# A change to a kernel

A Trainium2 kernel in raw Bass. Each change is traced through the code before it is run; then its result is given, and at the end why.

## The inputs

The reference program's inputs, by name, type and shape:

~~~text
L0_attn_x: float32 [4, 1024, 256]
L0_attn_Wq: float32 [256, 256]
L0_attn_bq: float32 [256]
L0_attn_Wk: float32 [256, 64]
L0_attn_bk: float32 [64]
L0_attn_Wv: float32 [256, 64]
L0_attn_bv: float32 [64]
L0_attn_Wc: float32 [64, 64]
L0_attn_We: float32 [64, 64]
L0_attn_Wo: float32 [256, 256]
L0_attn_bo: float32 [256]
L0_attn_gamma: float32 [256]
L0_attn_beta: float32 [256]
L0_ffn_W_r: float32 [256, 256]
L0_ffn_W_k: float32 [256, 256]
L0_ffn_W_v: float32 [256, 256]
L0_ffn_mu_r: float32 [256]
L0_ffn_mu_k: float32 [256]
~~~

## The kernel

This version passes the check below. Parts that the changes do not touch are left out, as marked.

~~~python
from contextlib import ExitStack
import numpy as np
import concourse.bass as bass
from concourse import mybir
P = 128
ALU = mybir.AluOpType
ACT = mybir.ActivationFunctionType
F32 = mybir.dt.float32
F32R = mybir.dt.float32r
AX_X = mybir.AxisListType.X
LN_EPS = 1e-5
DEN_EPS = 1e-6
def build(nc, x, wq, bq, wk, bk, wv, bv, wc, we, wo, bo, gamma, beta, w_r, w_k, w_v, mu_r, mu_k, out):
    NB, S, D = x.shape
    NC = S // P
    KD = D // P
    G, HD = 4, 16
    KV = G * HD
    HALF = P // 2
    T = NB * P
    XBUF, SLOTS = 3, 6
# ... lines 22 to 24 left out
    with ExitStack() as ctx:
        def sb(name, *shape):
            return ctx.enter_context(nc.sbuf_tensor(name, [P, *shape], F32))
        def pair(name, *shape):
            return [sb(f"{name}{i}", *shape) for i in range(2)]
        def sem(name):
            return ctx.enter_context(nc.semaphore(name))
        def bank(name, *shape):
            return ctx.enter_context(nc.psum_tensor(name, [P, *shape], F32))
        def flat(t):
            names = "abcd"[:len(t.shape) - 1]
            return t[:] if len(names) == 1 else t[:].rearrange(f"p {' '.join(names)} -> p ({' '.join(names)})")
# ... lines 37 to 41 left out
        ps_y = bank("ps_y", 512)
        x0, x1, x2 = bank("ps_x0", 512), bank("ps_x1", 512), bank("ps_x2", 512)
        z0, z1, z2, z3 = (ps_z[:, g, :] for g in range(G))
# ... lines 45 to 50 left out
        neg_one, neg_half, ln_eps = sb("neg_one", NB), sb("neg_half", NB), sb("ln_eps", NB)
        wait_carrier = sb("wait_carrier", 1)
        wc_in, we_in, bkv_col = sb("wc_in", 64), sb("we_in", 64), sb("bkv_col", 2)
        wcT, cewe = sb("wcT", 64), sb("cewe", KV)
# ... lines 55 to 58 left out
        wq_sb, wo_sb = sb("wq_sb", KD, 2, P), sb("wo_sb", 2, D)
# ... lines 60 to 62 left out
        x2_tok = [sb(f"x2_tok{i}", NB, D) for i in range(3)]
        stats0, mv0, rstd0, neg_mean0, nbias0 = sb("stats0", NB, 6), sb("mv0", NB, 2), sb("rstd0", NB), sb("neg_mean0", NB), sb("nbias0", NB)
        aT = sb("aT", KD, T)
        eq, qf = sb("eq", 2, T), pair("qf", 2, T)
        kb, ek, kf = sb("kb", NB, KV), sb("ek", NB, KV), sb("kf", NB, G, 2, HD)
        v_half, v_pad = sb("v_half", NB, 2, KV), pair("v_pad", NB, 2, G, 2, HD)
# ... lines 69 to 79 left out
        aT_p, wq_p = ([ctx.enter_context(nc.sbuf_tensor(f"{name}_{part}", [P, *shape], F32R)) for part in ("high", "low")]
# ... lines 81 to 83 left out
        s_aTh, s_aTl, wq_split = sem("aT_high"), sem("aT_low"), sem("wq_split")
# ... lines 85 to 89 left out
        stats2, mv2, rstd2, neg_mean2, nbias2 = sb("stats2", NB, 6), sb("mv2", NB, 2), sb("rstd2", NB), sb("neg_mean2", NB), sb("nbias2", NB)
        zT, dz = sb("zT", KD, NB, P + 1), sb("dz", KD, NB, P)
# ... lines 92 to 95 left out
        wkvT, bkv_lhs = view(k_act, 0, 2, D), view(k_act, 2 * D, 2, P)
# ... lines 97 to 99 left out
        wq_ready, out_stored, x_loaded = sem("wq_ready"), [sem(f"out_stored{i}") for i in range(2)], [sem(f"x_loaded{i}") for i in range(XBUF)]
        pool_link, pool_const, dve_const, bias_lhs = sem("pool_link"), sem("pool_const"), sem("dve_const"), sem("bias_lhs")
        prep_ps, prep_sb, ffn_w_ps, ffn_w_sb = sem("prep_ps"), sem("prep_sb"), sem("ffn_weights_ps"), sem("ffn_weights_ready")
        s_st0, s_rs0, s_nb0, s_a, s_xb, s_ab = (
            sem("stats0_done"), sem("rstd0_done"), sem("nbias0_ready"), sem("a_ready"), sem("xbeta_ready"), sem("abo_ready"))
        s_aT_ps, s_aT, s_q_ps, s_nq, s_eq, s_qf = (
            sem("aT_ps"), sem("aT_ready"), sem("q_ps"), sem("negq"), sem("expq"), sem("qf_ready"))
        s_kv_ps, s_kv, s_ek, s_ekm, s_kf, s_vh, s_vp = (
# ... lines 108 to 112 left out
        s_sc, s_pr, s_o, s_oT = sem("scores_ps"), sem("probs_ready"), sem("o_ps"), sem("oT_ready")
        s_y_ps, s_y, s_st1, s_rs1, s_t, s_x2 = (
            sem("y_ps"), sem("y_ready"), sem("stats1_done"), sem("rstd1_done"), sem("t_ready"), sem("x2_ready"))
        s_st2, s_rs2, s_nb2, s_z = sem("stats2_done"), sem("rstd2_done"), sem("nbias2_ready"), sem("z_ready")
        s_zT_ps, s_zcar, s_zT, s_dz, s_xk, s_xr = (
# ... lines 118 to 124 left out
        LAST = NC - 1
# ... lines 126 to 134 left out
        row_loads = [(dst[:], v.partition_broadcast(P)) for v, dst in ((bo, bo_bc), (beta, beta_bc), (gamma, gamma_bc))]
        row_loads += [(wo_sb[32 * g:32 * g + 32, :, :], wo[64 * g:64 * g + 64, :].rearrange("(a m) n -> m a n", a=2))
                      for g in range(G)]
# ... lines 138 to 144 stand in the diff
            def load(n):
                if n >= XBUF:
                    sp.wait_ge(s_xb, n - XBUF + 1)
# ... lines 148 to 179 left out
        def _(pool):
            PL = nc.gpsimd
# ... lines 182 to 186 left out
            def rstd(dst, mv, done, value):
                PL.tensor_tensor(dst[:], mv[:, :, 1], ln_eps[:], ALU.add).then_inc(done, 1)
                pool.wait_ge(done, value)
                PL.tensor_tensor(dst[:], dst[:], neg_half[:], ALU.pow).then_inc(done, 1)
            def scale_and_bias(n, mv, neg_mean, dst, nbias, stats_done, done, bias_done):
                pool.wait_ge(stats_done, 8 * n + 8)
                PL.tensor_tensor(neg_mean[:], mv[:, :, 0], neg_one[:], ALU.mult).then_inc(bias_done, 1)
# ... lines 194 to 206 left out
            def scale_residual(m):
                for b in range(NB + 1):
                    if b < NB:
                        pool.wait_ge(s_n1, b + 1)
                        PL.tensor_tensor(y_tok[:, b, :], y_tok[:, b, :], gamma_bc[:], ALU.mult).then_inc(s_t, 1)
                    if b:
                        pool.wait_ge(s_t, b)
                        PL.tensor_tensor(x2_tok[m % 3][:, b - 1, :], y_tok[:, b - 1, :], xb_tok[m % 2][:, b - 1, :],
                                         ALU.add).then_inc(s_x2, 1)
            def second_norm(m):
                if m >= 1:
                    pool.wait_ge(s_z, 4 * m)
                scale_and_bias(m, mv2, neg_mean2, rstd2, nbias2, s_st2, s_rs2, s_nb2)
            def add_bo(n):
# ... lines 221 to 223 left out
                PL.tensor_tensor(abo_tok[n % 2][:], a_tok[n % 2][:], bo_bc[:].unsqueeze(1).to_broadcast([P, NB, D]),
                                 ALU.add).then_inc(s_ab, 1)
            def add_beta(n):
                if n >= 2:
                    pool.wait_ge(s_x2, 4 * n - 4)
                pool.wait_ge(x_loaded[n % XBUF], x_value(n))
                PL.tensor_tensor(xb_tok[n % 2][:], x_in[n % XBUF][:], beta_bc[:].unsqueeze(1).to_broadcast([P, NB, D]),
                                 ALU.add).then_inc(s_xb, 1)
            def denominator_terms(n):
# ... lines 233 to 236 left out
                PL.tensor_tensor(prod[:], qf[n % 2][:], flat(ksum[n % 2]).unsqueeze(1).to_broadcast([P, 2, T]),
                                 ALU.mult).then_inc(s_prod, 1)
            def token_difference(m):
                for k in range(KD):
                    pool.wait_ge(s_zT, 2 * m + k + 1)
                    if m >= 1:
                        pool.wait_ge(s_xr, 2 * m - 1 + k)
                    PL.tensor_tensor(dz[:, k], zT[:, k, :, 1:P + 1], zT[:, k, :, 0:P], ALU.subtract).then_inc(s_dz, 1)
            def finish(m):
                for i in range(2):
# ... lines 247 to 249 left out
                    PL.tensor_tensor(out_tok[:, 2 * i:2 * i + 2, :], tanh_r[:, i].rearrange("p (b d) -> p b d", b=2),
                                     x2_tok[m % 3][:, 2 * i:2 * i + 2, :], ALU.add).then_inc(s_out, 1)
            def step(c):
                n, m, f = c + 1, c - 1, c - 2
                if f >= 0:
# ... lines 255 to 262 stand in the diff
                    add_beta(n)
                    denominator_terms(n)
                    second_norm(m)
                else:
# ... lines 267 to 269 left out
                    else:
                        pool.wait_ge(s_kf, 2 * n + 2)
# ... lines 272 to 285 stand in the diff
                if f >= 0:
                    finish(f)
            def finale(c):
                m, f = c - 1, c - 2
                token_difference(f)
                first_norm(m)
# ... lines 292 to 298 stand in the diff
                    pool.wait_ge(s_gl, 2 * i + 1)
                    pool.wait_ge(out_stored[i], 16 * c)
                    PL.tensor_tensor(out_tok[:, 2 * i, :], tanh_r[:, i, 0:D], x2_tok[c % 3][:, 2 * i, :],
                                     ALU.add).then_inc(s_lastp, 1)
            link(PL.memset(ident[:], 0.0))
            link(PL.affine_select(out=ident[:], in_=ident[:], compare_op=ALU.not_equal, fill=1.0, base=0,
# ... lines 305 to 312 left out
            PL.memset(neg_half[:], -0.5).then_inc(pool_const, 1)
            pool.wait_ge(pool_const, 1)
            for h in range(2):
                rows = slice(2 * h, 2 * h + 2)
                pool.wait_ge(s_var, h + 1)
                PL.tensor_tensor(rstd0[:, rows], rstd0[:, rows], neg_half[:, rows], ALU.pow).then_inc(s_rs0, 1)
            PL.tensor_tensor(neg_mean0[:], mv0[:, :, 0], neg_one[:], ALU.mult).then_inc(s_nb0, 1)
            pool.wait_ge(s_rs0, 2)
            pool.wait_ge(s_nb0, 1)
            PL.tensor_tensor(nbias0[:], neg_mean0[:], rstd0[:], ALU.mult).then_inc(s_nb0, 1)
# ... lines 323 to 329 left out
            for b in range(NB):
                rows = head_rows[32 * b:32 * b + 32, :, :].rearrange("p a (n d) -> p a n d", d=HD)
                last = PL.affine_select(out=rows, in_=rows, compare_op=ALU.not_equal, fill=1.0, base=0,
                                        pattern=[[-8, 2], [-1, 8], [0, HD]], channel_multiplier=1)
                if b < NB - 1:
                    link(last)
            last.then_inc(pool_const, 1)
# ... lines 337 to 342 stand in the diff
            add_beta(0)
            for c in range(LAST):
                step(c)
            finale(LAST)
        @block.tensor
        def _(pe):
            mm, tr = nc.tensor.matmul, nc.tensor.transpose
# ... lines 350 to 357 left out
            def keys_values(n):
                pe.wait_ge(s_aT, 2 * n + 2)
                for b in range(NB):
                    for k in range(KD):
                        last = mm(x0[:, b * P:(b + 1) * P], aT[:, k, b * P:(b + 1) * P], wkv_sb[:, k, :],
                                  start=(k == 0), stop=(k == KD - 1))
                last.then_inc(s_kv_ps, 1)
            def queries(n, a, bk_):
                for k in range(KD):
# ... lines 367 to 377 stand in the diff
            def keys_transposed(n):
                pe.wait_ge(s_kf, 2 * n + 2)
                if n >= 1:
                    pe.wait_ge(s_kd, n)
                for b in range(NB):
                    last = tr(x2[:, b * P:(b + 1) * P], kf[:, b, :, :, :], ident[:])
                last.then_inc(s_kT_ps, 1)
# ... lines 385 to 400 left out
            def spread_reciprocals(n, banks):
                pe.wait_ge(s_rden, n + 1)
                for a in range(2):
                    for b in range(NB):
                        rows = slice(32 * b, 32 * b + 32)
                        last = mm(banks[b][:, a * P:(a + 1) * P], head_rows[rows, a, :], rden[rows, :],
                                  start=True, stop=True, skip_group_check=True)
                last.then_inc(s_rb_ps, 1)
            def scores(c, b):
                if b == 0:
                    pe.wait_ge(s_kT, 2 * c + 2)
                    pe.wait_ge(s_qf, 2 * c + 2)
                    if c:
                        pe.wait_ge(s_pr, 8 * c)
                elif b == 1:
                    pe.wait_ge(s_rb, c + 1)
                else:
                    pe.wait_ge(s_pr, 8 * c + 2 * b)
                for u in range(2):
                    for g in range(G):
                        rows, t0 = slice(32 * g, 32 * g + 32), b * P + HALF * u
# ... lines 422 to 425 left out
            def outputs(c, b):
# ... lines 427 to 432 left out
                for u in range(2):
                    slot, t0 = (2 * c + u) % SLOTS, b * P + HALF * u
                    for g in range(G):
                        rows = slice(32 * g, 32 * g + 32)
# ... lines 437 to 451 left out
            def transpose_z(m, bk0, bk1):
                for b in range(NB):
                    pe.wait_ge(s_z, 4 * m + b + 1)
                    for k, bk_ in ((0, bk0), (1, bk1)):
                        last = tr(bk_[:, b * P:(b + 1) * P], z_tok[:, b, k * P:(k + 1) * P], ident[:])
                        if b == NB - 1:
                            last.then_inc(s_zT_ps, 1)
# ... lines 459 to 482 left out
            def mix_v(m, i, bk_):
                pe.wait_ge(s_ka, 2 * m + 2)
                for b in (2 * i, 2 * i + 1):
                    for k in range(KD):
                        last = mm(bk_[:, (b % 2) * D:(b % 2 + 1) * D], k_act[:, k, b * P:(b + 1) * P], wvT[:, k, :],
                                  start=(k == 0), stop=(k == KD - 1))
                last.then_inc(s_v_ps, 1)
            def mix_v_parts(m, i, bk_):
                pe.wait_ge(s_kah, ka_value(m))
                for b in (2 * i, 2 * i + 1):
                    out = bk_[:, (b % 2) * D:(b % 2 + 1) * D]
                    for k in range(KD):
                        for part in range(2):
                            mm(out, ka_p[0][:, k, b * P:(b + 1) * P], wv_p[part][:, k, :], start=(k == 0 and part == 0), stop=False)
                    if b == 0:
                        pe.wait_ge(s_kal, ka_value(m))
                    for k in range(KD):
                        last = mm(out, ka_p[1][:, k, b * P:(b + 1) * P], wv_p[0][:, k, :], start=False, stop=(k == KD - 1))
                last.then_inc(s_v_ps, 1)
# ... lines 502 to 521 left out
            def step(c):
# ... lines 523 to 531 left out
                if f >= 0:
                    pe.wait_ge(s_pr, 8 * c + 2)
                    spread_reciprocals(c, (z0, z1, z2, z3))
                    transpose_a(n, 1, (s_zT, 2 * f + 1))
                    pe.wait_ge(s_zT, 2 * f + 2)
                    out_projection(m, 0, x1)
                else:
# ... lines 539 to 546 left out
                    pe.wait_ge(s_pr, 8 * c + 2)
                    spread_reciprocals(c, (z0, z1, z2, z3))
                if m >= 0:
                    pe.wait_ge(s_aT, 2 * n + 1)
# ... lines 551 to 553 left out
                else:
                    keys_values(n)
                    scores(c, 1)
                middle_of_step(c, n, m, f)
            def first_full_step(c, n, m):
                transpose_a(n, 0, (s_kT, 2 * c + 2))
                transpose_a(n, 1, (s_den, c + 1))
# ... lines 561 to 570 stand in the diff
            def middle_of_step(c, n, m, f):
                if f >= 0:
                    pe.wait_ge(s_y, 2 * m + (1 if f else 2))
                    mix_r(f, 0, x1)
                    pe.wait_ge(s_y, 2 * m + 2)
                    mix_r(f, 1, x2)
# ... lines 577 to 597 stand in the diff
                elif m >= 0:
                    pe.wait_ge(s_y, 2 * m + 2)
                keys_transposed(n)
# ... lines 601 to 631 left out
            def finale(c):
# ... lines 633 to 635 left out
                pe.wait_ge(s_pr, 8 * c + 2)
# ... lines 637 to 647 left out
                pe.wait_ge(s_zT, 2 * f + 2)
# ... lines 649 to 654 left out
                pe.wait_ge(s_zT, 2 * f + 2)
# ... lines 656 to 663 left out
                mix_k(m, 0, z0)
                pe.wait_ge(s_rl, 2 * f + 2)
                mix_k(m, 1, z1)
                pe.wait_ge(s_th, 2 * f + 1)
                mix_r(m, 0, z2)
# ... lines 669 to 679 stand in the diff
                mix_k(c, 1, z1)
                pe.wait_ge(s_th, 2 * m + 1)
                pe.wait_ge(wr_split, 2)
                mix_r_parts(0, z2)
                pe.wait_ge(s_th, 2 * m + 2)
                mix_r_parts(1, z3)
# ... lines 686 to 699 left out
            pe.wait_ge(prep_sb, 1)
            mm(z0[0:64, 128:128 + KV], wcT[0:64, :], we_in[0:64, :], start=True, stop=True).then_inc(prep_ps, 1)
            keep_busy(3)
            for b in range(NB):
                pe.wait_ge(s_a, b + 1)
                for k, bk_ in ((0, x2), (1, x0)):
# ... lines 706 to 716 stand in the diff
                          start=True, stop=True)
            last.then_inc(prep_ps, 1)
            keep_busy(3)
            pe.wait_ge(prep_sb, 3)
            keys_values(0)
            pe.wait_ge(wq_ready, 1)
# ... lines 723 to 725 left out
            pe.wait_ge(s_kv, 2)
# ... lines 727 to 737 left out
        def _(act):
            AC = nc.scalar
            def copy(dst, src, **kw):
                return AC.activation(dst, src, ACT.Copy, **kw)
            def a_out(n, k):
# ... lines 743 to 745 left out
                copy(aT[:, k, :], (x2, x0)[k][:, :]).then_inc(s_aT, 1)
            def keys(n):
                act.wait_ge(s_kv, 2 * n + 1)
                if n >= 1:
                    act.wait_ge(s_kf, 2 * n)
                AC.activation(ek[:], kb[:], ACT.Exp).then_inc(s_ek, 1)
                act.wait_ge(s_kv, 2 * n + 2)
                copy(v_half[0:HALF, :, 0, :], v_half[0:HALF, :, 1, :]).then_inc(s_vh, 1)
            def queries(n, a, bk_):
                act.wait_ge(s_q_ps, 2 * n + a + 1)
                if n >= 1:
                    act.wait_ge(s_qf, 2 * n - 1 + a)
                AC.activation(eq[:, a, :], bk_[:, :], ACT.Relu, bias=neg_bq[:, a:a + 1], scale=-1.0).then_inc(s_nq, 1)
                act.wait_ge(s_nq, 2 * n + a + 1)
                AC.activation(eq[:, a, :], eq[:, a, :], ACT.Exp, scale=-1.0).then_inc(s_eq, 1)
            def values(n):
                act.wait_ge(s_kv, 2 * n + 2)
# ... lines 763 to 769 left out
            def double_keys(n):
                act.wait_ge(s_kf, 2 * n + 2)
                copy(kf[:, :, :, 1, :], kf[:, :, :, 0, :]).then_inc(s_kd, 1)
            def state_blocks(n):
                act.wait_ge(s_tail, n + 1)
                for u in range(2):
                    for j in range(2):
                        copy(state[:, (2 * n + 1 + u) % SLOTS, :, j, :], tail[n % 2][:, :, u, :],
                             scale=row_mask[:, j:j + 1]).then_inc(s_state, 1)
            def keys_transposed(n):
                act.wait_ge(s_ks, 4 * n + 4)
                if n >= 2:
                    act.wait_ge(s_sc, 8 * n - 8)
                for j in range(2):
                    copy(kfT[n % 2][:, :, j, :], x2[:, :].rearrange("p (r s) -> p r s", s=HALF),
                         scale=row_mask[:, j:j + 1]).then_inc(s_kT, 1)
            def reciprocals(n):
                act.wait_ge(s_rb_ps, n + 1)
# ... lines 788 to 800 stand in the diff
                act.wait_ge(s_nb1, 2 * m + 2)
                for b in range(NB):
                    AC.activation(y_tok[:, b, :], y_tok[:, b, :], ACT.Identity, bias=nbias1[:, b:b + 1],
                                  scale=rstd1[:, b:b + 1]).then_inc(s_n1, 1)
            def normalise_z(m):
                act.wait_ge(s_nb2, 2 * m + 2)
# ... lines 807 to 812 stand in the diff
                if m >= 1:
                    act.wait_ge(s_xr, 2 * m)
                copy(zT[:, :, :, 0], zT[:, :, :, P]).then_inc(s_zcar, 1)
                act.wait_ge(s_zcar, m + 1)
                for k, bk_ in ((0, bk0), (1, bk1)):
                    act.wait_ge(s_zT_ps, 2 * m + k + 1)
                    copy(zT[:, k, :, 1:P + 1], bk_[:, :].rearrange("p (b t) -> p b t", b=NB)).then_inc(s_zT, 1)
            def channel_k(m, n, bk_, parts=False):
                act.wait_ge(s_k_ps, 2 * m + n + 1)
                if m >= 1:
                    act.wait_ge(s_v_ps, 2 * m)
                AC.activation(k_act[:, n, :], bk_[:, :], ACT.Relu).then_inc(s_rl, 1)
                act.wait_ge(s_rl, 2 * m + n + 1)
                AC.activation(k_act[:, n, :], k_act[:, n, :], ACT.Square).then_inc(s_ka, 1)
                if parts:
                    act.wait_ge(s_ka, 2 * m + n + 1)
                    copy(ka_p[0][:, n, :], k_act[:, n, :]).then_inc(s_kah, 1)
# ... lines 830 to 834 left out
            def step(c):
# ... lines 836 to 839 left out
                if f >= 1:
                    reciprocals(c)
                a_out(n, 1)
                if f == 0:
                    normalise_z(0)
                    shift_z(0, x0, x2)
# ... lines 846 to 867 stand in the diff
                    gate_r(f, 1, x2)
# ... lines 869 to 882 stand in the diff
                    act.wait_ge(ffn_w_sb, 3)
                    copy(flat(wv_p[0]), flat(wvT)).then_inc(wv_split, 1)
                if m >= 1:
                    normalise_z(m)
            def finale(c):
                m, f = c - 1, c - 2
                reciprocals(c)
                shift_z(f, x1, x2)
                channel_k(f, 0, z0)
                channel_k(f, 1, z1)
                normalise_z(m)
# ... lines 894 to 901 stand in the diff
                gate_r(m, 1, z3)
                for k in range(KD):
                    act.wait_ge(s_xr, 2 * c + k + 1)
                    copy(xr_p[0][:, k, :], xr[:, k].rearrange("p b t -> p (b t)")).then_inc(s_xrh, 1)
                channel_k(c, 0, z0, True)
                channel_k(c, 1, z1, True)
# ... lines 908 to 916 left out
            copy(wkvT[0:64, :, :].rearrange("p i n -> p (i n)"), z1[0:64, :]).then_inc(prep_sb, 1)
            act.wait_ge(prep_ps, 2)
            copy(cewe[0:64, :], z0[0:64, 128:128 + KV]).then_inc(prep_sb, 1)
            act.wait_ge(q_in, Q_IN)
            for k in range(KD):
                last = copy(wq_sb[:, k, :, :].rearrange("p a (g m) -> p a g m", g=G),
                            wq_in[:, k, :].rearrange("p (g a m) -> p a g m", g=G, a=2))
            last.then_inc(wq_ready, 1)
            a_out(0, 0)
            a_out(0, 1)
# ... lines 927 to 934 stand in the diff
            act.wait_ge(s_ks, 4)
            for j in range(2):
                copy(kfT[0][:, :, j, :], x2[:, :].rearrange("p (r s) -> p r s", s=HALF),
                     scale=row_mask[:, j:j + 1]).then_inc(s_kT, 1)
            values(0)
            state_blocks(0)
            act.wait_ge(pool_const, 3)
            for c in range(LAST):
                step(c)
            finale(LAST)
        @block.vector
        def _(dve):
            V = nc.vector
# ... lines 948 to 957 stand in the diff
                if n >= 1:
# ... lines 959 to 973 stand in the diff
                dve.wait_ge(s_ekm, n + 1)
                for j in range(1 if n else 2):
                    V.scalar_tensor_tensor(out=kf[:, :, :, j, :], in0=kb[:].rearrange("p b (g d) -> p b g d", d=HD),
                                           scalar=1.0, in1=ek[:].rearrange("p b (g d) -> p b g d", d=HD),
                                           op0=ALU.add, op1=ALU.max).then_inc(s_kf, 2 if n else 1)
            def queries(n, a, bk_):
                dve.wait_ge(s_eq, 2 * n + a + 1)
                V.scalar_tensor_tensor(out=qf[n % 2][:, a, :], in0=bk_[:, :], scalar=bq_1[:, a:a + 1],
                                       in1=eq[:, a, :], op0=ALU.add, op1=ALU.max).then_inc(s_qf, 1)
            def key_sums(n):
# ... lines 984 to 986 left out
                for b in range(NB):
                    before = ksum[(n - 1) % 2][:, b, P - 1:P] if n else 0.0
                    V.tensor_tensor_scan(ksum[n % 2][:, b, :], ones[:], x2[:, b * P:(b + 1) * P], before,
                                         ALU.mult, ALU.add).then_inc(s_ks, 1)
            def states(n):
                dve.wait_ge(s_dS_ps, n + 1)
                V.tensor_tensor(tail[n % 2][:], x0[:, 0:NB * 2 * HD].rearrange("p (b u d) -> p b u d", b=NB, u=2),
                                tail[(n - 1) % 2][:, :, 1:2, :].to_broadcast([P, NB, 2, HD]), ALU.add).then_inc(s_tail, 1)
            def reciprocal(n):
# ... lines 996 to 998 left out
                V.tensor_scalar(rden[:], x0[:, 0:P], DEN_EPS, None, ALU.add).then_inc(s_den, 1)
                dve.wait_ge(s_den, n + 1)
                V.reciprocal(rden[:], rden[:]).then_inc(s_rden, 1)
            def prepare_denominators():
                dve.wait_ge(s_ks, 4)
                dve.wait_ge(s_qf, 2)
                V.tensor_tensor(prod[:], qf[0][:], flat(ksum[0]).unsqueeze(1).to_broadcast([P, 2, T]),
                                ALU.mult).then_inc(s_prod, 1)
            def mask(c, b):
# ... lines 1008 to 1010 left out
                V.tensor_tensor(probs[b % 2][:].rearrange("p g (r s) -> p g r s", s=HALF),
                                ps_z[:, :, 0:2 * P].rearrange("p g (r s) -> p g r s", s=HALF),
                                causal[:].unsqueeze(1).unsqueeze(1).to_broadcast([P, G, 4, HALF]),
                                ALU.mult).then_inc(s_pr, 2)
            def divide(c, b):
# ... lines 1016 to 1021 left out
                V.tensor_tensor(oT[c % 2][:, :, b, :].rearrange("p a (u s) -> p a u s", u=2),
                                ps_y[:, off:off + 2 * P].rearrange("p (u a s) -> p a u s", u=2, a=2),
                                rden_bc[c % 2][:, b, :, :].rearrange("p a (u s) -> p a u s", u=2), ALU.mult).then_inc(s_oT, 1)
            def add_residual(m, i, bk_):
                if i == 0:
                    dve.wait_ge(s_ab, m + 1)
                    if m >= 1:
                        dve.wait_ge(s_x2, 4 * m)
                        dve.wait_ge(s_rs1, 2 * m)
                dve.wait_ge(s_y_ps, 2 * m + i + 1)
                V.tensor_tensor(y_tok[:, 2 * i:2 * i + 2, :], bk_[:, :].rearrange("p (b d) -> p b d", b=2),
                                abo_tok[m % 2][:, 2 * i:2 * i + 2, :], ALU.add).then_inc(s_y, 1)
                dve.wait_ge(s_y, 2 * m + i + 1)
                row_stats(y_tok, stats1, s_st1, 8 * m, (2 * i, 2 * i + 1))
                if i == 1:
                    row_means(stats1, mv1, s_st1, 8 * m)
            def centre(m):
                dve.wait_ge(s_st1, 8 * m + 8)
# ... lines 1040 to 1052 stand in the diff
            def second_stats(m, rows=range(NB)):
                if m >= 1:
                    dve.wait_ge(s_nb2, 2 * m)
                dve.wait_ge(s_x2, 4 * m + rows[-1] + 1)
                row_stats(x2_tok[m % 3], stats2, s_st2, 8 * m, rows)
                if rows[-1] == NB - 1:
                    row_means(stats2, mv2, s_st2, 8 * m)
            def token_shift(m, k, dst, mu, done, read):
                if m >= 1:
                    dve.wait_ge(read, 2 * m)
# ... lines 1063 to 1072 stand in the diff
                dve.wait_ge(s_v_ps, 2 * m + i + 1)
                V.scalar_tensor_tensor(out=tanh_r[:, i, :], in0=tanh_r[:, i, :], scalar=1.0, in1=bk_[:, :],
                                       op0=ALU.add, op1=ALU.mult).then_inc(s_gt, 1)
            def step(c):
# ... lines 1077 to 1082 left out
                    norm_x(n + 1)
                if f < 0:
                    short_step(c, n, m)
# ... lines 1086 to 1094 stand in the diff
                mask(c, 1)
                keys_values(n)
                centre(m)
                key_features(n)
                low_a(n)
                second_residual(m)
# ... lines 1101 to 1112 left out
                low_part(f, 0)
                low_part(f, 1)
                reciprocal(n)
                divide(c, 3)
                gate(f, 0, x1)
# ... lines 1118 to 1124 stand in the diff
                if m >= 1:
                    dve.wait_ge(s_v_ps, 2 * m)
                V.tensor_tensor(ka_p[1][:, n, :], k_act[:, n, :], ka_p[0][:, n, :].bitcast(F32), ALU.subtract).then_inc(s_kal, 1)
            def short_step(c, n, m):
                if m >= 0:
                    low_a(n)
                    add_residual(m, 0, x1)
                    add_residual(m, 1, x2)
# ... lines 1133 to 1140 stand in the diff
                queries(n, 0, x0)
                if m >= 0:
                    second_stats(m, (0, 1))
                queries(n, 1, x1)
# ... lines 1145 to 1154 left out
            def finale(c):
# ... lines 1156 to 1171 left out
                add_residual(c, 0, x2)
                add_residual(c, 1, x0)
                token_shift(f, 0, *for_r)
                token_shift(f, 1, *for_r)
                centre(c)
                token_shift(m, 0, *for_k)
# ... lines 1178 to 1190 stand in the diff
                    dve.wait_ge(s_xrh, k + 1)
                    V.tensor_tensor(xr_p[1][:, k, :], xr[:, k].rearrange("p b t -> p (b t)"), xr_p[0][:, k, :].bitcast(F32),
                                    ALU.subtract).then_inc(s_xrl, 1)
                gate(m, 0, x1)
                gate(m, 1, ps_y)
                low_part(c, 0)
                low_part(c, 1)
                for b in range(NB):
# ... lines 1199 to 1201 left out
                    V.scalar_tensor_tensor(out=tanh_r[:, i, cols], in0=tanh_r[:, i, cols], scalar=1.0,
                                           in1=(x1, ps_y, x0, x2)[b][:, 0:D], op0=ALU.add, op1=ALU.mult).then_inc(s_gl, 1)
                    if b % 2:
                        dve.wait_ge(out_stored[i], 16 * c)
                        dve.wait_ge(s_gl, b + 1)
                        V.tensor_tensor(out_tok[:, b, :], tanh_r[:, i, cols], x2_tok[c % 3][:, b, :], ALU.add).then_inc(s_last, 1)
            for t in (*v_pad, v_half, tail[1]):
                V.memset(t[:], 0.0)
            V.memset(state[:, 0, :, :, :], 0.0).then_inc(s_state, 1)
            V.memset(ones[:], 1.0).then_inc(dve_const, 1)
            dve.wait_ge(x_loaded[0], x_value(0))
            for h in range(2):
                rows = slice(2 * h, 2 * h + 2)
                row_stats(x_in[0], stats0, s_st0, 0, (2 * h, 2 * h + 1))
                dve.wait_ge(s_st0, 4 * h + 2)
                V.memset(wait_carrier[:], 0.0)
                for b in (2 * h, 2 * h + 1):
                    V.bn_aggr(mv0[:, b, :], stats0[:, b, :]).then_inc(s_st0, 1)
                dve.wait_ge(s_st0, 4 * h + 4)
                V.tensor_scalar(rstd0[:, rows], mv0[:, rows, 1], LN_EPS, None, ALU.add).then_inc(s_var, 1)
# ... lines 1222 to 1229 left out
            def norm_x_scale(n):
                dve.wait_ge(s_st0, 8 * n + 8)
                for b in range(NB):
                    dve.wait_ge(s_rs0, 2 * n + (2 if n else b // 2 + 1))
                    V.tensor_scalar(a_tok[n % 2][:, b, :], x_in[n][:, b, :], mv0[:, b, 0:1], rstd0[:, b:b + 1], ALU.subtract,
                                    ALU.mult).then_inc(s_a, 1)
            norm_x_scale(0)
            norm_x(1)
# ... lines 1238 to 1244 stand in the diff
            queries(0, 0, x1)
            key_sums(0)
            queries(0, 1, z0)
# ... lines 1248 to 1272 left out
~~~

## The check

Each version is built for the chip and then run in the instruction-level simulator with its race detector on. The run must end, and the outputs must be finite and agree with the reference within bounds. A version can fail by a data race, a semaphore race, a deadlock, NaN or inf, wrong values, a read of memory that it has not written, or a refusal by the build. The simulator fills memory that was never written with NaN and refuses most reads of bytes that still belong to an earlier tile.

## Change 1, to the kernel above

~~~diff
--- before.py
+++ after.py
@@ -138,7 +138,7 @@
         row_loads += [(dst[:], v.rearrange("(k p) -> p k", p=P)) for v, dst in ((mu_r, mu_r_col), (mu_k, mu_k_col))]
         KV_IN, C_IN, BIAS_IN, Q_IN, FFN_IN, ROWS_IN = (
             16 * len(part) for part in (kv_loads, c_loads, bias_loads, q_loads, ffn_loads, row_loads))
-        ka_value = lambda m: 2 * m + 2 if m < LAST else 2 * (LAST - 2) + 2
+        ka_value = lambda m: 2 * m + 2 if m < LAST - 1 else 2 * m
         x_value = lambda n: 16 * (n // XBUF) + 16
         @block.sync
         def _(sp):
@@ -255,8 +255,6 @@
                     token_difference(f)
                 if n + 1 < NC:
                     norm_x(n + 1)
-                if f == 0:
-                    add_beta(n - 1)
                 if f >= 0:
                     add_bo(n)
                     first_norm(m)
@@ -272,14 +270,13 @@
                     if m < 0:
                         add_bo(n)
                         add_beta(n)
-                        pool.wait_ge(wq_split, 1)
-                        PL.tensor_tensor(wq_p[1][:], wq_sb[:], wq_p[0][:].bitcast(F32), ALU.subtract).then_inc(wq_split, 1)
                         pool.wait_ge(wr_split, 1)
                         PL.tensor_tensor(wr_p[1][:], wrT[:], wr_p[0][:].bitcast(F32), ALU.subtract).then_inc(wr_split, 1)
                     denominator_terms(n)
                     if m >= 0:
                         second_norm(m)
                         add_bo(n)
+                        add_beta(n)
                     else:
                         pool.wait_ge(wv_split, 1)
                         PL.tensor_tensor(wv_p[1][:], wvT[:], wv_p[0][:].bitcast(F32), ALU.subtract).then_inc(wv_split, 1)
@@ -292,7 +289,18 @@
                 second_norm(m)
                 first_norm(c)
                 token_difference(m)
-                second_norm(c)
+                for h in range(2):
+                    rows = slice(2 * h, 2 * h + 2)
+                    pool.wait_ge(s_st2, 8 * c + 4 * h + 4)
+                    if h == 0:
+                        pool.wait_ge(s_z, 4 * c)
+                    PL.tensor_tensor(neg_mean2[:, rows], mv2[:, rows, 0], neg_one[:, rows], ALU.mult).then_inc(s_nb2, 1)
+                    PL.tensor_tensor(rstd2[:, rows], mv2[:, rows, 1], ln_eps[:, rows], ALU.add).then_inc(s_rs2, 1)
+                    pool.wait_ge(s_rs2, 2 * c + 2 * h + 1)
+                    PL.tensor_tensor(rstd2[:, rows], rstd2[:, rows], neg_half[:, rows], ALU.pow).then_inc(s_rs2, 1)
+                    pool.wait_ge(s_rs2, 2 * c + 2 * h + 2)
+                    pool.wait_ge(s_nb2, 2 * c + 2 * h + 1)
+                    PL.tensor_tensor(nbias2[:, rows], neg_mean2[:, rows], rstd2[:, rows], ALU.mult).then_inc(s_nb2, 1)
                 finish(f)
                 finish(m)
                 for i in range(2):
@@ -337,6 +345,8 @@
             pool.wait_ge(pool_const, 2)
             PL.memset(zT[:], 0.0).then_inc(pool_const, 1)
             pool.wait_ge(pool_const, 3)
+            pool.wait_ge(wq_split, 1)
+            PL.tensor_tensor(wq_p[1][:], wq_sb[:], wq_p[0][:].bitcast(F32), ALU.subtract).then_inc(wq_split, 1)
             pool.wait_ge(rows_in, ROWS_IN)
             pool.wait_ge(s_prod, 1)
             add_bo(0)
@@ -367,11 +377,11 @@
                     last = mm(bk_[:, :], wq_sb[:, k, a, :], aT[:, k, :], start=(k == 0), stop=(k == KD - 1))
                 last.then_inc(s_q_ps, 1)
             def query_parts(n, a, bk_):
-                pe.wait_ge(s_aTh, 2 * n - 2)
+                pe.wait_ge(s_aTh, 2 * n)
                 for k in range(KD):
                     for part in range(2):
                         mm(bk_[:, :], wq_p[part][:, k, a, :], aT_p[0][:, k, :], start=(k == 0 and part == 0), stop=False)
-                pe.wait_ge(s_aTl, 2 * n - 2)
+                pe.wait_ge(s_aTl, 2 * n)
                 for k in range(KD):
                     last = mm(bk_[:, :], wq_p[0][:, k, a, :], aT_p[1][:, k, :], start=False, stop=(k == KD - 1))
                 last.then_inc(s_q_ps, 1)
@@ -561,10 +571,10 @@
                 out_projection(m, 0, x1)
                 pe.wait_ge(s_aT, 2 * n + 2)
                 transpose_z(0, x0, x2)
+                pe.wait_ge(s_pr, 8 * c + 2)
+                spread_reciprocals(c, (z0, z1, z2, z3))
                 pe.wait_ge(s_y, 2 * m + 1)
                 out_projection(m, 1, x1)
-                pe.wait_ge(s_pr, 8 * c + 2)
-                spread_reciprocals(c, (z0, z1, z2, z3))
                 scores(c, 1)
                 pe.wait_ge(s_zT, 2)
                 keys_values(n)
@@ -577,21 +587,15 @@
                 outputs(c, 0)
                 scores(c, 2)
                 pe.wait_ge(s_kv, 2 * n + 2)
-                if m >= 0:
-                    pe.wait_ge(wq_split, 2)
-                    query_parts(n, 0, x0)
-                else:
-                    queries(n, 0, x0)
+                pe.wait_ge(wq_split, 2)
+                query_parts(n, 0, x0)
                 if f >= 0:
                     pe.wait_ge(s_th, 2 * f + 1)
                 elif m >= 0:
                     pe.wait_ge(s_y, 2 * m + 1)
                 else:
                     pe.wait_ge(ffn_w_sb, 1)
-                if m >= 0:
-                    query_parts(n, 1, x1)
-                else:
-                    queries(n, 1, x1)
+                query_parts(n, 1, x1)
                 outputs(c, 1)
                 if f >= 0:
                     pe.wait_ge(s_th, 2 * f + 2)
@@ -669,11 +673,11 @@
                 pe.wait_ge(s_th, 2 * f + 2)
                 mix_r(m, 1, z3)
                 pe.wait_ge(s_zT, 2 * m + 2)
+                transpose_z(c, x0, x2)
                 pe.wait_ge(s_gt, 2 * f + 1)
-                mix_v(m, 0, x1)
-                transpose_z(c, x0, x2)
+                mix_v_parts(m, 0, x1)
                 pe.wait_ge(s_gt, 2 * f + 2)
-                mix_v(m, 1, ps_y)
+                mix_v_parts(m, 1, ps_y)
                 pe.wait_ge(s_rl, 2 * m + 1)
                 mix_k(c, 0, z0)
                 pe.wait_ge(s_rl, 2 * m + 2)
@@ -706,11 +710,11 @@
                     last = tr(bk_[:, b * P:(b + 1) * P], a_tok[0][:, b, k * P:(k + 1) * P], ident[:])
                     if b == NB - 1:
                         last.then_inc(s_aT_ps, 1)
-                if b == 0:
-                    pe.wait_ge(prep_sb, 2)
-                i, k = b // KD, b % KD
-                mm(ps_y[:, (k * 2 + i) * KV:(k * 2 + i + 1) * KV], wkvT[0:64, i, k * P:(k + 1) * P],
-                   cewe[0:64, :], start=True, stop=True)
+            pe.wait_ge(prep_sb, 2)
+            for i in range(2):
+                for k in range(KD):
+                    mm(ps_y[:, (k * 2 + i) * KV:(k * 2 + i + 1) * KV], wkvT[0:64, i, k * P:(k + 1) * P],
+                       cewe[0:64, :], start=True, stop=True)
             pe.wait_ge(bias_lhs, 1)
             for i in range(2):
                 last = mm(ps_y[:, 256 + i * KV:256 + (i + 1) * KV], bkv_lhs[0:64, i, :], cewe[0:64, :],
@@ -788,13 +792,13 @@
                 if n >= 2:
                     act.wait_ge(s_oT, 4 * n - 4)
                 copy(rden_bc[n % 2][:].rearrange("p b a t -> p b (a t)"), ps_z[:, :, 0:2 * P]).then_inc(s_rb, 1)
-            def normalise_x(n):
+            def normalise_x(n, rows=range(NB)):
                 act.wait_ge(x_loaded[n % XBUF], x_value(n))
                 act.wait_ge(s_nb0, 2 * n + 2)
                 if n >= 2:
                     act.wait_ge(s_aT_ps, 2 * n - 2)
                     act.wait_ge(s_ab, n - 1)
-                for b in range(NB):
+                for b in rows:
                     AC.activation(a_tok[n % 2][:, b, :], x_in[n % XBUF][:, b, :], ACT.Identity, bias=nbias0[:, b:b + 1],
                                   scale=rstd0[:, b:b + 1]).then_inc(s_a, 1)
             def normalise_y(m):
@@ -807,6 +811,8 @@
                 if m >= 1:
                     act.wait_ge(s_zT_ps, 2 * m)
                 for b in range(NB):
+                    if m == LAST and b == 2:
+                        act.wait_ge(s_nb2, 2 * m + 4)
                     AC.activation(z_tok[:, b, :], x2_tok[m % 3][:, b, :], ACT.Identity, bias=nbias2[:, b:b + 1],
                                   scale=rstd2[:, b:b + 1]).then_inc(s_z, 1)
             def shift_z(m, bk0, bk1):
@@ -846,22 +852,25 @@
                 if c == 0:
                     act.wait_ge(ffn_w_ps, 1)
                     copy(flat(wrT), x1[:, :]).then_inc(ffn_w_sb, 1)
-                if c >= 1:
-                    for k in range(KD):
-                        act.wait_ge(s_aT, 2 * n + k + 1)
-                        copy(aT_p[0][:, k, :], aT[:, k, :]).then_inc(s_aTh, 1)
-                if c <= 2:
+                if c in (0, 2):
                     reciprocals(c)
+                for k in range(KD):
+                    act.wait_ge(s_aT, 2 * n + k + 1)
+                    copy(aT_p[0][:, k, :], aT[:, k, :]).then_inc(s_aTh, 1)
+                if c == 1:
+                    reciprocals(c)
+                if c == 0:
+                    keys(n)
                 if n + 1 < NC:
                     normalise_x(n + 1)
-                keys(n)
+                if c >= 1:
+                    keys(n)
                 if f >= 0:
                     gate_r(f, 0, x1)
                 if c == 1:
                     normalise_y(m)
                 double_keys(n)
                 if c == 0:
-                    copy(flat(wq_p[0]), flat(wq_sb)).then_inc(wq_split, 1)
                     act.wait_ge(ffn_w_sb, 1)
                     copy(flat(wr_p[0]), flat(wrT)).then_inc(wr_split, 1)
                 if f >= 0:
@@ -869,14 +878,16 @@
                 queries(n, 0, x0)
                 queries(n, 1, x1)
                 values(n)
-                state_blocks(n)
                 if c == 0:
                     act.wait_ge(ffn_w_ps, 2)
                     copy(flat(wkT), x1[:, :]).then_inc(ffn_w_sb, 1)
+                    keys_transposed(n)
+                state_blocks(n)
                 if f >= 0:
                     channel_k(f, 0, x1, True)
                     channel_k(f, 1, x0, True)
-                keys_transposed(n)
+                if c >= 1:
+                    keys_transposed(n)
                 if c == 0:
                     act.wait_ge(ffn_w_ps, 3)
                     copy(flat(wvT), x1[:, :], scale=0.5).then_inc(ffn_w_sb, 1)
@@ -894,8 +905,8 @@
                 shift_z(m, x0, x2)
                 gate_r(f, 0, z2)
                 gate_r(f, 1, z3)
-                channel_k(m, 0, z0)
-                channel_k(m, 1, z1)
+                channel_k(m, 0, z0, True)
+                channel_k(m, 1, z1, True)
                 normalise_z(c)
                 shift_z(c, x0, x2)
                 gate_r(m, 0, z2)
@@ -927,8 +938,11 @@
             act.wait_ge(prep_ps, 3)
             copy(flat(wkv_sb), ps_y[:, 0:256])
             copy(bkv_bc[:], ps_y[:, 256:384]).then_inc(prep_sb, 1)
+            copy(flat(wq_p[0]), flat(wq_sb)).then_inc(wq_split, 1)
+            normalise_x(1, (0, 1))
             act.wait_ge(dve_const, 2)
             keys(0)
+            normalise_x(1, (2, 3))
             queries(0, 0, x1)
             queries(0, 1, z0)
             act.wait_ge(s_kT_ps, 1)
@@ -948,10 +962,10 @@
             def row_stats(src, stats, done, value, rows):
                 for b in rows:
                     V.bn_stats(stats[:, b, :], src[:, b, :]).then_inc(done, 1)
-            def row_means(stats, mv, done, value):
-                dve.wait_ge(done, value + NB)
+            def row_means(stats, mv, done, value, rows=range(NB)):
+                dve.wait_ge(done, value + len(rows))
                 V.memset(wait_carrier[:], 0.0)
-                for b in range(NB):
+                for b in rows:
                     V.bn_aggr(mv[:, b, :], stats[:, b, :]).then_inc(done, 1)
             def norm_x(n):
                 dve.wait_ge(x_loaded[n % XBUF], x_value(n))
@@ -959,15 +973,17 @@
                     dve.wait_ge(s_nb0, 2 * n)
                 row_stats(x_in[n % XBUF], stats0, s_st0, 8 * n, range(NB))
                 row_means(stats0, mv0, s_st0, 8 * n)
-            def keys_values(n):
+            def keys_values(n, parts=(0, 1)):
                 dve.wait_ge(s_kv_ps, n + 1)
                 if n >= 1:
                     dve.wait_ge(s_vp, 4 * n)
                     dve.wait_ge(s_dS_ps, n)
                 kv = x0[:, :].rearrange("p (b n) -> p b n", b=NB)
                 bias = bkv_bc[:].unsqueeze(1).to_broadcast([P, NB, 2 * KV])
-                V.tensor_tensor(kb[:], kv[:, :, 0:KV], bias[:, :, 0:KV], ALU.add).then_inc(s_kv, 1)
-                V.tensor_tensor(v_half[:, :, 1, :], kv[:, :, KV:2 * KV], bias[:, :, KV:2 * KV], ALU.add).then_inc(s_kv, 1)
+                if 0 in parts:
+                    V.tensor_tensor(kb[:], kv[:, :, 0:KV], bias[:, :, 0:KV], ALU.add).then_inc(s_kv, 1)
+                if 1 in parts:
+                    V.tensor_tensor(v_half[:, :, 1, :], kv[:, :, KV:2 * KV], bias[:, :, KV:2 * KV], ALU.add).then_inc(s_kv, 1)
             def key_features(n):
                 dve.wait_ge(s_ek, n + 1)
                 V.tensor_scalar(ek[:], ek[:], 1.0, None, ALU.min).then_inc(s_ekm, 1)
@@ -1040,13 +1056,13 @@
                 for b in range(NB):
                     V.scalar_tensor_tensor(out=y_tok[:, b, :], in0=y_tok[:, b, :], scalar=mv1[:, b, 0:1], in1=gamma_bc[:],
                                            op0=ALU.subtract, op1=ALU.mult).then_inc(s_t, 1)
-            def second_residual(m):
+            def second_residual(m, rows=range(NB)):
                 dve.wait_ge(s_rs1, 2 * m + 2)
                 dve.wait_ge(s_xb, m + 1)
                 if m >= 3:
                     dve.wait_ge(s_out, 2 * m - 4)
                     dve.wait_ge(s_z, 4 * m - 8)
-                for b in range(NB):
+                for b in rows:
                     dve.wait_ge(s_t, 4 * m + b + 1)
                     V.scalar_tensor_tensor(out=x2_tok[m % 3][:, b, :], in0=y_tok[:, b, :], scalar=rstd1[:, b:b + 1],
                                            in1=xb_tok[m % 2][:, b, :], op0=ALU.mult, op1=ALU.add).then_inc(s_x2, 1)
@@ -1063,10 +1079,9 @@
                 dve.wait_ge(s_dz, 2 * m + k + 1)
                 V.scalar_tensor_tensor(out=dst[:, k], in0=dz[:, k], scalar=mu[:, k:k + 1],
                                        in1=zT[:, k, :, 0:P], op0=ALU.mult, op1=ALU.add).then_inc(done, 1)
-            def token_difference(m):
-                for k in range(KD):
-                    dve.wait_ge(s_zT, 2 * m + k + 1)
-                    V.tensor_tensor(dz[:, k], zT[:, k, :, 1:P + 1], zT[:, k, :, 0:P], ALU.subtract).then_inc(s_dz, 1)
+            def token_difference(m, k):
+                dve.wait_ge(s_zT, 2 * m + k + 1)
+                V.tensor_tensor(dz[:, k], zT[:, k, :, 1:P + 1], zT[:, k, :, 0:P], ALU.subtract).then_inc(s_dz, 1)
             for_k, for_r = (xk, mu_k_col, s_xk, s_k_ps), (xr, mu_r_col, s_xr, s_r_ps)
             def gate(m, i, bk_):
                 dve.wait_ge(s_th, 2 * m + i + 1)
@@ -1086,9 +1101,10 @@
                     return
                 if f == 0:
                     add_residual(m, 0, x1)
-                    add_residual(m, 1, x1)
                 token_shift(f, 0, *for_r)
                 token_shift(f, 1, *for_r)
+                if f == 0:
+                    add_residual(m, 1, x1)
                 if f >= 1:
                     add_residual(m, 0, x1)
                     add_residual(m, 1, x2)
@@ -1118,7 +1134,7 @@
                 gate(f, 1, x2)
             def low_a(n):
                 for k in range(KD):
-                    dve.wait_ge(s_aTh, 2 * n - 3 + k)
+                    dve.wait_ge(s_aTh, 2 * n - 1 + k)
                     V.tensor_tensor(aT_p[1][:, k, :], aT[:, k, :], aT_p[0][:, k, :].bitcast(F32), ALU.subtract).then_inc(s_aTl, 1)
             def low_part(m, n):
                 dve.wait_ge(s_kah, ka_value(m) - 1 + n)
@@ -1133,8 +1149,10 @@
                     mask(c, 1)
                     keys_values(n)
                 else:
-                    keys_values(n)
+                    keys_values(n, (0,))
                     mask(c, 1)
+                    keys_values(n, (1,))
+                    low_a(n)
                 key_features(n)
                 divide(c, 0)
                 mask(c, 2)
@@ -1178,13 +1196,21 @@
                 token_shift(m, 1, *for_k)
                 token_shift(m, 0, *for_r)
                 token_shift(m, 1, *for_r)
-                second_residual(c)
-                second_stats(c)
+                for h in range(2):
+                    rows = (2 * h, 2 * h + 1)
+                    second_residual(c, rows)
+                    if h == 0:
+                        dve.wait_ge(s_nb2, 2 * c)
+                    dve.wait_ge(s_x2, 4 * c + 2 * h + 2)
+                    row_stats(x2_tok[c % 3], stats2, s_st2, 8 * c, rows)
+                    row_means(stats2, mv2, s_st2, 8 * c + 4 * h, rows)
+                low_part(m, 0)
+                low_part(m, 1)
                 gate(f, 0, x1)
                 gate(f, 1, ps_y)
-                token_difference(c)
-                token_shift(c, 0, *for_k)
-                token_shift(c, 1, *for_k)
+                for k in range(KD):
+                    token_difference(c, k)
+                    token_shift(c, k, *for_k)
                 token_shift(c, 0, *for_r)
                 token_shift(c, 1, *for_r)
                 for k in range(KD):
@@ -1238,7 +1264,6 @@
             dve.wait_ge(q_in, Q_IN)
             V.tensor_scalar(neg_bq[:], bq_col[:], -1.0, None, ALU.mult)
             V.tensor_scalar(bq_1[:], bq_col[:], 1.0, None, ALU.add).then_inc(dve_const, 1)
-            norm_x_scale(1)
             dve.wait_ge(prep_sb, 3)
             keys_values(0)
             key_features(0)
~~~

### Trace

1. Hunks in order.
- `ka_value`: 2m+2 for m < LAST-1, else 2m (s_kah, s_kal).
- Pool step: `add_beta(n - 1)` at f == 0 removed; `add_beta(n)` added in step c=1 (xb_tok, s_xb, s_x2). The wq_p[1] subtract moves to the Pool prologue (wq_split).
- Pool finale: `second_norm(c)` split into halves (s_st2, s_rs2, s_nb2, s_z).
- PE `query_parts` waits 2n on s_aTh, s_aTl, and now runs at c=0 too.
- PE `first_full_step`: `spread_reciprocals` before `out_projection(m, 1, x1)`.
- PE finale: `transpose_z(c)` earlier; `mix_v_parts(m, ..)` replaces `mix_v`.
- PE prologue: ps_y matmuls after the transposes.
- ACT: `normalise_x` takes rows and runs for n=1 in the prologue; `normalise_z` gains a wait on s_nb2; aT_p[0] copies run at c=0; step order changes; wq_p[0] copy moves to the prologue; finale `channel_k(m, .., True)`.
- DVE: `row_means`, `keys_values`, `second_residual`, `token_difference` split; `low_a` recounted and added at c=0; `add_residual(0, 1, x1)` moved; finale in halves with `low_part(m, ..)`; `norm_x_scale(1)` removed.

2. s_aTh/s_aTl counts. ACT now copies at c=0 (n=1): values 1, 2; at step n the values are 2n-1+k. `low_a` waits `2 * n - 1 + k`, `query_parts` waits 2n. n=1: 1, 2 and 2; n=2: 3, 4 and 4. The counts agree. Does the copy overwrite aT_p[0] while `query_parts(n-1)` reads it? ACT `queries(n-1, 1)` waited on s_q_ps = 2n earlier in its stream, which closes it. DVE `low_a(n)` follows DVE `queries(n-1, 1)`, which waited on s_eq. Does `a_out(2, k)` overwrite aT under `low_a(1)`? `query_parts(1)` waits s_aTl ≥ 2, and ACT `queries(1)` follows it; closed.

3. Cycle at c=0? PE: `keys_values(1)`, `scores(0, 1)`, outputs, `scores(0, 2)` waiting s_pr ≥ 4, then s_kv ≥ 4, s_aTl ≥ 2. DVE: `keys_values(1, (0,))` gives s_kv 3, `mask(0, 1)` gives s_pr 4, part 1 gives s_kv 4, then `low_a(1)`. ACT: `reciprocals(0)`, copies, `keys(1)` waiting s_kv 3 then 4. The copies precede `keys(1)`, so `low_a` does not depend on it. No cycle appears.

4. wq_split. ACT prologue copy increments to 1, Pool subtract to 2, PE waits 2. The copy reads wq_sb, written by ACT's own `wq_ready` copies. The Trainium skill, "VectorE: DVE Perf Modes", warns that a same-engine read-after-write is not made safe by order alone. The chain: PE `pe.wait_ge(wq_ready, 1)` comes after `prep_ps` 3, so `act.wait_ge(prep_ps, 3)` does not imply wq_ready. `a_out(0, k)` stands between, with waits in lines left out. No printed wait orders the last wq_sb write before this read on ACT; previously the copy sat after `queries(0, ..)`, whose s_q_ps wait follows PE's wq_ready wait. This is a candidate race. A possible cover: `copy(bkv_bc..).then_inc(prep_sb, 1)` only increments and does not wait. `a_out` waits on PE's s_aT_ps, which does not pass through wq_ready. The Pool subtract reads wq_sb after wq_split ≥ 1, an ACT increment issued later.

5. `normalise_x(1)` in the ACT prologue waits x_loaded and `s_nb0 ≥ 4`. Pool's prologue gives s_nb0 1, 2. Values 3, 4 need Pool `norm_x(1)`. In Pool `step(c)`, `norm_x(n + 1)` starts at n+1 = 2. The before version's `norm_x_scale(1)` waited s_rs0 ≥ 4, so a Pool `norm_x(1)` exists in the prologue, in lines 323 to 329, left out. It needs s_st0 ≥ 16 from DVE `norm_x(1)`, which precedes `prep_sb ≥ 3` on DVE. ACT gives prep_sb 3 before waiting; no cycle. s_a: 4 from DVE, then 5 to 8 from ACT, same totals. Could s_a increments from both engines interleave? ACT's follow `a_out(0, k)`, which needs the transposes that waited s_a ≥ 4. Closed.

6. rstd0 and nbias0 overwrite. Pool `norm_x(2)` in step 0 rewrites rstd0/nbias0 while ACT `normalise_x(1, (2, 3))` reads them. Pool's `norm_x` body is left out; `second_norm` shows the pattern of waiting s_z. Separately, Pool waits `s_prod ≥ 1` before step 0; DVE `prepare_denominators` waits s_qf ≥ 2, which needs s_eq 2, from ACT `queries(0, 1)`, issued after those activations. That chain closes it. mv0: DVE `norm_x(2)` waits s_nb0 ≥ 4, after Pool's reads.

7. add_beta. Steps: prologue 0, c=0 gives 1, c=1 gives 2 with wait s_x2 ≥ 4 (x2 of m=0, already required by `second_norm(0)` just before), c=2 gives 3. s_xb stays in order; the SP load wait is met earlier.

8. `first_full_step` (c=2, m=1, f=0). PE writes x1 with `out_projection(1, 1)` after s_y ≥ 3. DVE: `add_residual(1, 0)`, `token_shift(0, k, r)` waiting s_dz from Pool, which waits s_zT from ACT `shift_z(0)` after `transpose_z(0)`, earlier on PE. `shift_z(0)` precedes `reciprocals(2)` on ACT. `mix_r(0, 0, x1)` waits s_y ≥ 2m+2 = 4. No cycle.

9. ACT c=0 order: `keys_transposed(1)` before `state_blocks(1)`. It waits s_ks ≥ 8; the own wait of DVE `key_sums(1)` is only for the PE transposes. PE's use of s_state before that lies in lines left out.

10. ka counts. Steps run f = 0..LAST-3, giving s_kah up to 2·LAST-4. Finale `channel_k(f = LAST-2)` has no parts. m = LAST-1 brings 2·LAST-2 = 2m; c brings 2·LAST = 2c. `ka_value` matches both. `low_part(m, n)` waits 2m-1+n and s_v_ps ≥ 2m. `channel_k(c)` waits s_v_ps ≥ 2c, after `mix_v_parts(m, 1)`, which waited s_kal, so ka_p and k_act are free.

11. Finale halves. s_st2: stats 8c+1, 8c+2; `row_means` waits 8c+2, gives 8c+4; second half waits 8c+4+2, ends 8c+8. Pool waits 8c+4, 8c+8. s_rs2 reaches 2c+2, 2c+4; s_nb2 the same; ACT waits 2c+2 then 2c+4. `transpose_z(c)` waits s_zT ≥ 2c for the banks and s_z from `normalise_z(c)`. ACT before it: `gate_r(f)`, `channel_k(m)`, whose matmuls precede on PE. DVE stats precede `low_part(m)`, then `gate(f)`, which PE waits for after the transpose. No cycle. Does `shift_z(c)` overwrite zT early? It waits s_xr ≥ 2c. dz overwrite follows the DVE reads of `token_shift(m)`, with s_zT chained through that same wait.

12. PE prologue: `prep_sb ≥ 2` now follows the transposes; s_a from DVE does not depend on PE. Indices (k·2+i)·64 cover ps_y 0..255 as before.

13. Weighing. Counts and deadlock checks close. The riskiest new access is the moved `copy(flat(wq_p[0]), flat(wq_sb))`. Four ACT instructions lie between it and the last wq_sb write, and the skill page measured that an intervening instruction removes the stale read; the waits of `a_out` are unseen. No printed wait on `wq_ready` stands before it on ACT, so a race report stays possible, but nothing printed makes it certain. The forecast is a pass with moderate confidence, a data race being the alternative.

Verdict before the run: it passes the check (chance of passing: 57 in 100).

### Result

The version failed with a data race.

~~~text
RaceCondition: Single-core race (core 0)
READ(wq_sb) without proper synchronization with prior op WRITE(wq_sb) which is Activation instruction #11, but this READ is only synchronized with Activation instructions through #10.
Prior Instruction I-2820 : ACT Activation wait:S[q_weights_in]>=80 out=[dt.float32@wq_sb_set:[[512, 128], [1, 256]]] in=[dt.float32@xr_set+512:[[1024, 128], [32, 2], [64, 4], [1, 32]], 0, 1, 0] func=ActivationFunctionType.Copy 
Current Instruction I-2829 : ACT Activation out=[dt.float32r@wq_high_set:[[512, 128], [1, 512]]] in=[dt.float32@wq_sb_set:[[512, 128], [1, 512]], 0, 1, 0] func=ActivationFunctionType.Copy  update:S[wq_split]++1
~~~

## Trying a fix

Step 4 names this race: the moved `wq_p[0]` copy, I-2829, reads `wq_sb` unordered after Activation #11, I-2820, the 256-column write for one `k`. Synchronization reaches only #10. The repair needs `wq_ready`, incremented by the last `wq_sb` copy, awaited directly before the read.

~~~diff
--- before.py
+++ after.py
@@ -939,4 +939,5 @@
             copy(flat(wkv_sb), ps_y[:, 0:256])
             copy(bkv_bc[:], ps_y[:, 256:384]).then_inc(prep_sb, 1)
+            act.wait_ge(wq_ready, 1)
             copy(flat(wq_p[0]), flat(wq_sb)).then_inc(wq_split, 1)
             normalise_x(1, (0, 1))
~~~

The single increment of `wq_ready` comes after both `wq_sb` copies, and the PE already relies on the same count to read both halves. The producer stands earlier on ACT and needs nothing after the new wait, so no cycle arises and no count changes. The Pool subtract follows through `wq_split`. The remaining risk is a second fault in the reordered steps or the finale that this early race hid; the printed counts there close. Chance of passing: 82 in 100.

The patched version passed the check.

The run confirms that the wait closes the reported race and uncovers no second fault; the patched version was not run on a chip. The patch cures the fault with a real semaphore order from the fill copies to the read. The Pool subtract, which reads `wq_sb` after `wq_split` ≥ 1, inherits that order. All of the change is kept, and the printed code shows no other place to mend. No hunk is proven alone.

## Why change 1 failed

The check's message gives the rule: a read needs proper synchronization with the prior write, even on one engine. Before the change the copy stood in step c = 0, after ACT `queries(0, ..)`. The `s_q_ps` waits there follow PE's `wq_ready` wait, and its `s_nq` waits cover earlier ACT work.

Harm on a chip is not settled. The Trainium skill, "VectorE: DVE Perf Modes", reports stale same-engine reads and says AWS's compiler requires a semaphore there. Its finding that an intervening op removes the stale read is stated for DVE ops, and here four ScalarE copies stand between the last fill copy and the read.

The trace in hindsight. Step 4 found the fault and gave reasons why `prep_ps`, `prep_sb` and `s_aT_ps` are no cover.

Step 13 then discounted it: "the skill page measured that an intervening instruction removes the stale read". That finding names a DVE op and describes chip timing, while the check asks for synchronization with the write. Its count of four instructions is right but does not bear on the check.

Step 13 also leaned on "the waits of `a_out` are unseen" and named no closing line for its riskiest access, so the pass rested on unprinted lines. The printed ACT code guards its own read-after-write pairs with waits, such as `act.wait_ge(s_nq, ..)`, `act.wait_ge(s_rl, ..)` and, with `parts`, `act.wait_ge(s_ka, ..)`. That pattern pointed to a data race.

Two slips elsewhere do not bear on the failure. Step 1 writes `add_residual(0, 1, x1)`, but at f = 0 the call has m = 1. Step 10 gives the `s_kal` wait to `mix_v_parts(m, 1)`; it stands under `if b == 0`, so it is in `mix_v_parts(m, 0)`, earlier on the PE, and the conclusion holds. The counts in steps 2, 8, 10 and 11 hold on recount, and the patched version passed with those lines unchanged.

To carry over. When a read moves earlier on the engine that wrote the buffer, find an explicit drain between the two, or the semaphore wait, direct or through another engine, that follows an increment by the writer or by a later compute instruction of its engine. Here the second fill copy's increment covers both fill copies. Intervening instructions do not satisfy the race detector, and a wait that was only inherited at the old position is lost in the move.
